# A change to a kernel

A Trainium2 kernel in raw Bass. Each change is traced through the code before it is run; then its result is given, and at the end why.

## The inputs

From the reference program:

~~~python
kernel_name = 'mk_seq_preln_d4_jaxref_r8_a6e85f'
~~~

The reference program's inputs, by name, type and shape:

~~~text
L0_attn_x: float32 [16, 256, 128]
L0_attn_w_qkv: float32 [128, 384]
L0_attn_w_out: float32 [128, 128]
L0_attn_head_scales: float32 [8]
L0_ffn_centroids: float32 [8, 128]
L0_ffn_ln_g: float32 [8, 128]
L0_ffn_ln_b: float32 [8, 128]
L0_ffn_w1: float32 [8, 512, 128]
L0_ffn_b1: float32 [8, 512]
L0_ffn_w2: float32 [8, 128, 512]
L0_ffn_b2: float32 [8, 128]
L1_attn_Wq: float32 [128, 128]
L1_attn_Wk: float32 [128, 128]
L1_attn_Wv: float32 [128, 128]
L1_attn_lq1: float32 [4]
L1_attn_lq2: float32 [4]
L1_attn_lk1: float32 [4]
L1_attn_lk2: float32 [4]
L1_attn_Wo: float32 [128, 128]
L1_attn_bo: float32 [128]
L1_attn_ln1_g: float32 [128]
L1_attn_ln1_b: float32 [128]
L1_attn_ln2_g: float32 [128]
L1_attn_ln2_b: float32 [128]
L1_attn_W1: float32 [512, 128]
L1_attn_b1: float32 [512]
L1_attn_W2: float32 [128, 512]
L1_attn_b2: float32 [128]
L1_ffn_weight: float32 [128, 128]
L1_ffn_bias: float32 [128]
L2_attn_Wq: float32 [128, 128]
L2_attn_Wk: float32 [128, 128]
L2_attn_Wv: float32 [128, 128]
L2_attn_Wo: float32 [128, 128]
L2_attn_bo: float32 [128]
L2_attn_Aq: float32 [16, 128]
L2_attn_Bq: float32 [128, 16]
L2_attn_Ak: float32 [16, 128]
L2_attn_Bk: float32 [128, 16]
L2_attn_Av: float32 [16, 128]
L2_attn_Bv: float32 [128, 16]
L2_attn_Ao: float32 [16, 128]
L2_attn_Bo: float32 [128, 16]
L2_ffn_router_w: float32 [128, 14]
L2_ffn_w1: float32 [14, 128, 256]
L2_ffn_b1: float32 [14, 256]
L2_ffn_w2: float32 [14, 256, 128]
L2_ffn_b2: float32 [14, 128]
L3_attn_Wkqv: float32 [16, 128, 264]
L3_attn_bkqv: float32 [16, 264]
L3_attn_Wp: float32 [128, 128]
L3_attn_bp: float32 [128]
L3_ffn_Wr: float32 [128, 8]
L3_ffn_br: float32 [8]
L3_ffn_W1: float32 [8, 128, 128]
L3_ffn_b1: float32 [8, 128]
L3_ffn_W2: float32 [8, 128, 128]
L3_ffn_b2: float32 [8, 128]
~~~

## The kernel

This version passes the check below. Parts that the changes do not touch are left out, as marked.

~~~python
from contextlib import ExitStack
import numpy as np
import concourse.bass as bass
from concourse import mybir
ALU = mybir.AluOpType
ACT = mybir.ActivationFunctionType
AX = mybir.AxisListType
F32 = mybir.dt.float32
BF16 = mybir.dt.bfloat16
U32 = mybir.dt.uint32
P = 128
SEQS, SEQ_LEN, DIM = 16, 256, 128
SEQ_TILES = SEQ_LEN // P
GROUP_SEQS = 2
TILES = GROUP_SEQS * SEQ_TILES
TOK = TILES * P
GROUPS = SEQS // GROUP_SEQS
BANK = 512
LN_EPS = 1e-5
NEG = -1.0e30
FLT_MAX = float(np.finfo(np.float32).max)
DIFF_HEADS = 16
DIFF_Q = 2 * DIFF_HEADS
DIFF_D = 4
DIFF_V = 8
LAMBDA_INIT = 0.8 - 0.6 * float(np.exp(-0.3))
DIFF_FF = 512
MX_BLOCK = 32
MX_BLOCKS = DIM // MX_BLOCK
MX_MAX = 7.5
MX_MAGIC = 1.5 * 2.0**20
MX_STEP_OF_MAGIC = 1.0 / (1.5 * 2.0**23)
LORA_SCALE = 1.0 / 16
MAX_EXPERTS = 14
class Attention:
    def __init__(self, name, heads, v_depth, score_rows, causal, blocks):
        self.name, self.heads, self.v_depth, self.rows = name, heads, v_depth, score_rows
        self.causal, self.blocks = causal, blocks
        self.units = GROUP_SEQS * heads
class Experts:
    def __init__(self, name, experts, chunks, func):
        self.name, self.n, self.chunks, self.func = name, experts, chunks, func
        self.steps = experts * chunks
GEO = Attention("geo", 8, 16, 17, True, 4)
LORA = Attention("lora", 16, 8, 8, False, 2)
WIDE = Attention("wide", 16, 8, 128, True, 16)
SPLIT_Q = [0, 0, 0, 1, 1, 2]
SPLIT_K = [0, 1, 2, 0, 1, 0]
SPLIT_ROWS = len(SPLIT_Q) * LORA.v_depth
HALF_ROWS = P // 2
MOE0 = Experts("moe0", 8, 4, ACT.Relu)
MOE2 = Experts("moe2", 14, 2, ACT.Gelu)
MOE3 = Experts("moe3", 8, 1, ACT.Relu)
CAPACITY = SEQS * SEQ_LEN // MOE3.n
class Stream:
    def __init__(self, name, bank, turns):
        self.name, self.bank, self.turns = name, bank, turns
    def turn_no(self, turn):
        return self.turns.index(turn) + 1
EARLY = Stream("early", 0, ["geo_in", "geo_out", "moe0_router", "moe0_in", "diff_in", "diff_out", "diff_ff",
                            "mx_in"])
LATE = Stream("late", 4, ["lora_in", "lora_out", "moe2_in", "wide_in", "wide_out", "moe3_router", "moe3_in"])
BLOCK_BANKS = 3
S_BANKS = 2
PT_BANK, O_BANK = 2, 3
TURN_BANK = 2
H_BANKS = 2
SMALL_BANK, Y_BANK = 2, 3
TURN_LAG, VALUES_LAG = 2, 3
RING = 2
OCTET = 8
STRIP = 32
def block_of(at, kt, qt):
    return kt + qt if at.causal else kt * SEQ_TILES + qt
def merged(lengths):
    at, done, order = [0] * len(lengths), [0.0] * len(lengths), []
    totals = [sum(w) for w in lengths]
    while True:
        open_ = [k for k, w in enumerate(lengths) if at[k] < len(w)]
        if not open_:
            return order
        k = min(open_, key=lambda k: (done[k] + lengths[k][at[k]] / 2) / totals[k])
        order.append(k)
        done[k] += lengths[k][at[k]]
        at[k] += 1
def attention_weights(at, blocks):
    unit = 1.8 if at.causal else 2.2
    return ([1.5, 1.0, 1.5] + [1.9] * (blocks // 2) + [1.5] + [3.0] * (2 if at is LORA else 0)
            + [unit] * at.units + [unit] * VALUES_LAG
            + [1.0, 1.5, 1.5, 1.5, 1.0])
def experts_weights(m, router_steps):
    return [1.5, 1.0] + [1.5] * router_steps + [2.1] * m.steps + [2.1, 1.0, 1.0, 1.0]
DIFF_PARTS = [2.2, 2.2, 2.4, 2.2, 0.4, 2.2, 1.1, 2.2, 2.2]
def stretched(*parts):
    return [w * share / sum(weights) for share, weights in parts for w in weights]
WEIGHTS = {
    EARLY: stretched(
        (34, attention_weights(GEO, GEO.blocks) + experts_weights(MOE0, 6) + [1.5, 1.0, 1.5, 1.0, 1.5, 1.5]),
        (37, DIFF_PARTS * (TILES + 1)),
        (29, [1.0, 1.5, 1.5, 2.0, 1.5, 1.0, 1.5, 3.5, 3.5, 3.5, 1.0] + [1.5, 1.0, 6.0, 1.5, 1.5, 1.0])),
    LATE: stretched(
        (29, attention_weights(LORA, LORA.blocks)), (29, experts_weights(MOE2, 5)),
        (29, attention_weights(WIDE, WIDE.blocks)), (13, experts_weights(MOE3, 6))),
}
def sequence_model(nc, a, out):
    ctx = ExitStack()
    with ctx:
        def sb(name, shape, dt=F32):
            return ctx.enter_context(nc.sbuf_tensor(name, shape, dt))
        def sem(name):
            return ctx.enter_context(nc.semaphore(name))
# ... lines 112 to 117 left out
        rank = sb("rank", [P, MAX_EXPERTS])
        minus_half = sb("minus_half", [P, DIFF_HEADS])
        dirs = sb("dirs", [P, GEO.heads, 3])
        geo_raw = sb("geo_raw", [P, 3 * DIM])
        geo_qk = sb("geo_qk", [P, GEO.blocks, 4, 32])
# ... lines 123 to 169 left out
        taken = sb("taken", [P, MOE3.n])
        x, z, zz, aT, stats, mean_var, rstd = {}, {}, {}, {}, {}, {}, {}
        neg_max, probs, probs_T, hidden, yT, v_pad, out_T, inv_sum = {}, {}, {}, {}, {}, {}, {}, {}
        lg, lg_max, is_max, first, chosen, chosen_T, shut_T, gate = {}, {}, {}, {}, {}, {}, {}, {}
        for s in (EARLY, LATE):
            own = lambda name, shape, dt=F32: sb(f"{s.name}_{name}", shape, dt)
            heads = 8 if s is EARLY else 16
            x[s] = own("x", [P, TILES, DIM])
            z[s] = own("z", [P, TILES, DIM])
            zz[s] = own("zz", [P, TILES, DIM])
            aT[s] = own("aT", [P, TOK])
            stats[s] = own("stats", [P, TILES, 6])
            mean_var[s] = own("mean_var", [P, TILES, 2])
            rstd[s] = own("rstd", [P, TILES])
            neg_max[s] = own("neg_max", [P, RING, 2])
            room = own("room", [P, 2 * RING, TOK])
            probs[s] = room[:, 0:RING, :].rearrange("p r (q k) -> p r q k", q=2)
            probs_T[s] = room[:, RING:, :]
            hidden[s] = room[:, 0:4 if s is EARLY else RING, :]
            v_pad[s] = own("v_pad", [P, TILES, heads, STRIP])
            out_T[s] = own("out_T", [P, GROUP_SEQS * heads // OCTET, TOK])
            inv_sum[s] = own("inv_sum", [P, 16, 1])
            yT[s] = zz[s][:, :, :].rearrange("p t d -> p (t d)")
            lg[s] = own("lg", [P, TILES, MAX_EXPERTS])
            lg_max[s] = own("lg_max", [P, TILES, 1])
            is_max[s] = own("is_max", [P, TILES, MAX_EXPERTS])
            first[s] = own("first", [P, TILES, 1])
            chosen[s] = own("chosen", [P, TILES, MAX_EXPERTS])
            chosen_T[s] = out_T[s][0:MAX_EXPERTS, 0, :]
            shut_T[s] = out_T[s][0:MAX_EXPERTS, 1, 0:TOK // 2].bitcast(BF16)
            gate[s] = own("gate", [P, TILES, 1])
        geo_blocks = sb("geo_blocks", [P, GEO.blocks, TOK])
        lora_a, lora_b = z[EARLY][0:16, :, :], zz[EARLY][0:16, :, :]
        bT = geo_blocks[:, 0, :]
        heads_T = sb("heads_T", [P, WIDE.heads, TOK])
        flat = heads_T[:, :, :].rearrange("p b n -> p (b n)")
        stacks = flat[:, 0:4096].bitcast(BF16).rearrange("p (w b n) -> p w b n", w=2, n=TOK)
        parts = flat[:, 4096:4096 + 3 * TOK].bitcast(BF16).rearrange("p (w i n) -> p w i n", w=2, i=3)
# ... lines 208 to 230 left out
        ps = ctx.enter_context(nc.psum_tensor("ps", [P, 8, BANK], F32))
# ... lines 232 to 248 left out
        chain = sem("chain")
        to_turn, turned, turn_kept, var_ready, eps_added, rstd_ready = {}, {}, {}, {}, {}, {}
# ... lines 251 to 309 left out
        LOADED = 16 * len(loads)
        WIDE_HALVES = 2
        HALF = WIDE.heads // WIDE_HALVES
        wide_raw = heads_T[:, 0:2 * 2 * HALF * P // TOK, :].rearrange(
            "p a b -> p (a b)").rearrange("p (b h w c) -> p b h w c", b=2, h=HALF, w=2)
        def chain_of(eng, semaphore):
            counts = {semaphore.name: [semaphore, 0]}
            open_ = []
            def tell(ins, told):
                entry = counts.setdefault(told.name, [told, 0])
                entry[1] += 1
                if entry not in open_:
                    open_.append(entry)
                return ins.then_inc(told, 1)
            def tick(ins):
                return tell(ins, semaphore)
            def settle():
                for told, value in open_:
                    eng.wait_ge(told, value)
                open_.clear()
            def link(ins):
                tick(ins)
                settle()
            return tick, settle, link, tell
        def mx_quantise(dve, link, src, groups, dst):
            n = groups * MX_BLOCK
            amax = mx_amax[:, 0:groups, :]
# ... lines 337 to 355 left out
        with nc.Block() as block:
            @block.sync
            def _(sp):
                for b in range(WIDE_HALVES):
                    sp.dma_start(wide_raw[:, b], a["wide_qk"][:, b]).then_inc(wide_raw_here[b], 16)
                for dst, src in loads:
                    sp.dma_start(dst, src).then_inc(weights_here, 16)
                sp.wait_ge(weights_here, LOADED)
            @block.gpsimd
            def _(pool):
                tick, settle, link, tell = chain_of(pool, const_ready)
                for tile, v in ((ident, 0.0), (ident_bf, 0.0), (causal_neg, NEG), (tri, 1.0),
                                (ones_bf, 1.0), (pick, 0.0), (taken, 0.0), (minus_half, -0.5)):
                    tick(pool.memset(tile[tuple(slice(None) for _ in tile.shape)], v))
                for s in (EARLY, LATE):
                    tick(pool.memset(v_pad[s][:, :, :, :], 0.0))
                for e in range(MAX_EXPERTS):
                    tick(pool.memset(rank[:, e:e + 1], float(MAX_EXPERTS - e)))
                root = float(np.float32(1.0) / np.sqrt(np.float32(3.0)))
                tick(pool.memset(dirs[:, :, :], -root))
                settle()
                for s, at in ((EARLY, GEO), (LATE, LORA)):
                    tick(pool.memset(v_pad[s][:, :, :, at.v_depth:at.v_depth + 1], 1.0))
                by_bit = [dirs[:, 4:8, 0:1],
                          dirs[:, :, 1:2].rearrange("p (x b y) i -> p x b (y i)", b=2, y=2)[:, :, 1, :],
                          dirs[:, :, 2:3].rearrange("p (x b) i -> p x (b i)", b=2)[:, :, 1:2]]
                for v in by_bit:
                    tick(pool.memset(v, root))
                for tile in (ident, ident_bf):
                    tick(pool.affine_select(out=tile[:, :], in_=tile[:, :], compare_op=ALU.not_equal, fill=1.0,
                                            base=0, pattern=[[-1, P]], channel_multiplier=1))
                tick(pool.affine_select(out=causal_neg[:, 0:P], in_=causal_neg[:, 0:P], compare_op=ALU.is_gt,
                                        fill=0.0, base=0, pattern=[[1, P]], channel_multiplier=-1))
                tick(pool.affine_select(out=tri[:, :], in_=tri[:, :], compare_op=ALU.is_ge,
                                        fill=0.0, base=0, pattern=[[1, P]], channel_multiplier=-1))
                tick(pool.affine_select(out=pick[:, :, :], in_=pick[:, :, :], compare_op=ALU.not_equal,
                                        fill=1.0, base=0, pattern=[[-1, MAX_EXPERTS], [0, P]],
                                        channel_multiplier=1))
                settle()
            CONST = 12 + MAX_EXPERTS + 1 + 3 + 2 + 3
            @block.tensor
            def _(pe):
                pe.wait_ge(weights_here, LOADED)
                for h in range(WIDE.heads):
                    b, i = divmod(h, HALF)
                    if i == 0:
                        pe.wait_ge(wide_raw_here[b], 16)
                    if h >= 4:
                        pe.wait_ge(wide_kept, h - 3)
                    q_T, k_T = wide_raw[:, b, i, 0, :], wide_raw[:, b, i, 1, :]
                    pe.matmul(ps[:, h % 4, 0:P], q_T, k_T, start=True, stop=True)
                    pe.matmul(ps[:, h % 4, P:P + 1], k_T, wide_bq[:, h:h + 1], start=True, stop=True)\
                        .then_inc(wide_ready, 1)
                for i in range(4):
                    mm = pe.matmul(ps[:, 4, i * P:(i + 1) * P], lora_a[:, i, :], lora_b[:, i, :],
                                   start=True, stop=True)
                mm.then_inc(lora_mixed, 1)
                for e in range(MOE0.n):
                    for c in range(MOE0.chunks):
                        mm = pe.matmul(ps[:, 5, e * 4 + c:e * 4 + c + 1], m0_w1[:, e, c * P:(c + 1) * P],
                                       m0_b[:, e:e + 1], start=True, stop=True)
                mm.then_inc(ln_bias_ready, 1)
                pe.wait_ge(const_ready, CONST)
                pe.wait_ge(mx_w_ready, 1)
                pe.transpose(ps[:, 6, 0:P], mx_w[:, :], ident[:, :]).then_inc(mx_w_turned, 1)
            @block.scalar
            def _(act):
                act.wait_ge(lam_ready, 1)
                act.activation(lam_exp[:, :], lam_sum[:, :], ACT.Exp).then_inc(lam_exped, 1)
            @block.vector
            def _(dve):
                tick, settle, link, tell = chain_of(dve, prep_chain)
                tick(dve.memset(geo_qk[:, :, :, :], 0.0))
                dve.wait_ge(weights_here, LOADED)
                dve.wait_ge(const_ready, CONST)
                raw = geo_raw[:, 0:2 * DIM].rearrange("p (b j d) -> p b j d", b=4, j=4)
                settle()
                tick(dve.tensor_scalar(geo_qk[:, 0:2, :, 0:16], raw[:, 0:2], 0.25, None, ALU.mult))
                tick(dve.tensor_copy(geo_qk[:, 2:4, :, 0:16], raw[:, 2:4]))
                heads_raw = geo_raw[:, 0:2 * DIM].rearrange("p (w h d) -> p w h d", w=2, h=GEO.heads)
                for w in range(2):
                    tick(dve.tensor_tensor(geo_tmp[:, w * 8:(w + 1) * 8, :], heads_raw[:, w, :, 0:3],
                                           dirs[:, :, :], ALU.mult))
                settle()
                link(dve.tensor_reduce(geo_dot[:, :], geo_tmp[:, :, :], AX.X, ALU.add))
                link(dve.tensor_tensor(geo_dot[:, 0:8], geo_dot[:, 0:8], head_scales[:, :], ALU.mult))
                tick(dve.tensor_copy(geo_qk[:, :, :, 16], geo_dot[:, :].rearrange("p (b j) -> p b j", b=4)))
                lam_v = lams[:, :, :].rearrange("p (i k) d -> p i k d", i=2)
                link(dve.tensor_tensor(lam_tmp[:, :, :], lam_v[:, :, 0, :], lam_v[:, :, 1, :], ALU.mult))
                dve.tensor_reduce(lam_sum[:, :], lam_tmp[:, :, :], AX.X, ALU.add).then_inc(lam_ready, 1)
                tick(dve.tensor_scalar(diff_w[:, 0:DIM], diff_w[:, 0:DIM], DIFF_D**-0.5, None, ALU.mult))
                tick(dve.tensor_scalar(diff_wo[:, :], diff_wo[:, :], 1.0 - LAMBDA_INIT, None, ALU.mult))
                dve.wait_ge(lam_exped, 1)
                link(dve.tensor_tensor(neg_lam[:, :], lam_exp[:, 1:2], lam_exp[:, 0:1], ALU.subtract))
                tick(dve.tensor_scalar(neg_lam[:, :], neg_lam[:, :], LAMBDA_INIT, None, ALU.subtract))
                blocks = mx_w[:, :].rearrange("p (g k) -> p g k", k=MX_BLOCK)
                mx_quantise(dve, link, blocks, MX_BLOCKS, blocks).then_inc(mx_w_ready, 1)
                for h in range(WIDE.heads):
                    dve.wait_ge(wide_ready, h + 1)
                    tick(dve.tensor_scalar(wide_m[:, h, :], ps[:, h % 4, 0:P], DIM**-0.5, None, ALU.mult))
                    dve.tensor_scalar(wide_c[:, h:h + 1], ps[:, h % 4, P:P + 1], DIM**-0.5, None, ALU.mult)\
                        .then_inc(wide_kept, 1)
                dve.wait_ge(lora_mixed, 1)
                link(dve.scalar_tensor_tensor(out=lora_w[:, :, :], in0=ps[:, 4, :].rearrange(
                    "p (i c) -> p i c", i=4), scalar=LORA_SCALE, in1=lora_w[:, :, :],
                    op0=ALU.mult, op1=ALU.add))
                tick(dve.tensor_scalar(lora_w[:, 0, :], lora_w[:, 0, :], float(LORA.v_depth)**-0.5, None, ALU.mult))
                dve.wait_ge(ln_bias_ready, 1)
                tick(dve.tensor_tensor(m0_b1[:, :], ps[:, 5, 0:MOE0.steps], m0_b1[:, :], ALU.add))
                for e in range(MOE0.n):
                    tick(dve.tensor_scalar(m0_w1[:, e, :], m0_w1[:, e, :], m0_g[:, e:e + 1], None, ALU.mult))
                dve.wait_ge(mx_w_turned, 1)
                tick(dve.tensor_copy(mx_wT[:, :], ps[:, 6, 0:P]))
                settle()
        def take_steps(streams, programs):
            for k in merged([WEIGHTS[s] for s in streams]):
                next(programs[k])
            for program in programs:
                assert next(program, None) is None, "a program has more steps than weights"
        def steps(n):
            for _ in range(n):
                yield
        def group_block(block, streams, load_from, store_to):
            @block.sync
            def _(sp):
                if EARLY in streams:
                    sp.dma_start(x[EARLY][:, :, :], load_from).then_inc(x_here, 16)
                    sp.wait_ge(x_here, 16)
                if LATE in streams:
                    sp.wait_ge(result_sent, 16)
                    sp.sem_clear(result_sent)
                    sp.sem_inc(result_free, 1)
                    for w, order in ((0, SPLIT_Q), (1, SPLIT_K)):
                        sp.wait_ge(parts_ready, w + 1)
                        for j, i in enumerate(order):
                            for half in range(2):
                                lo = half * HALF_ROWS + j * LORA.v_depth
                                sp.dma_start(
                                    stacks[lo:lo + LORA.v_depth, w, :, :],
                                    parts[half * HALF_ROWS:(half + 1) * HALF_ROWS, w, i, :])\
                                    .then_inc(stacks_here, 16)
                    sp.wait_ge(x_done, 1)
                    sp.dma_start(store_to, result[:, :, :]).then_inc(result_sent, 16)
            @block.tensor
            def _(pe):
                def turn(s, name, src, bank=TURN_BANK):
                    pe.wait_ge(to_turn[s], s.turn_no(name))
                    for t in range(TILES):
                        mm = pe.transpose(ps[:, s.bank + bank, t * P:(t + 1) * P], src[:, t, :], ident[:, :])
                    mm.then_inc(turned[s], 1)
                def is_kept(s, name):
                    pe.wait_ge(turn_kept[s], s.turn_no(name))
                def token_major(bank, left_T, right, n=P):
                    for t in range(TILES):
                        mm = pe.matmul(ps[:, bank, t * n:(t + 1) * n], left_T[:, t * P:(t + 1) * P], right,
                                       start=True, stop=True)
                    return mm
                def attention(s, at, in_name, weight_of, v_right, q_of, k_of, out_name, out_weight):
                    sig = lambda what: sems[at, what]
                    B = s.bank
# ... lines 516 to 573 left out
                    if at is not LORA:
                        pe.wait_ge(sig("block_kept_act"), at.blocks // 2)
                        pe.wait_ge(sig("block_kept_dve"), at.blocks // 2)
                    pe.wait_ge(sig("v_kept"), 1)
                    if at is LORA:
# ... lines 579 to 603 left out
                def turn_chosen(s, m):
                    pe.wait_ge(sems[m, "chosen_ready"], 1)
                    for t in range(TILES):
                        mm = pe.transpose(ps[0:m.n, s.bank + SMALL_BANK, t * P:(t + 1) * P],
                                          chosen[s][:, t, 0:m.n], ident[:, :])
                    mm.then_inc(sems[m, "chosen_turned"], 1)
                def experts(s, m, in_T, w1_of, w2_of, b2):
                    sig = lambda what: sems[m, what]
                    B = s.bank
                    pe.wait_ge(sig("shut_ready"), 1)
                    def second(n):
                        pe.wait_ge(sig("h_kept"), n + 1)
                        pe.matmul(ps[:, B + Y_BANK, :], w2_of(n), hidden[s][:, n % RING, :],
                                  start=(n == 0), stop=False).then_inc(sig("h_used"), 1)
                    for n in range(m.steps + 1):
                        if n >= 2:
                            second(n - 2)
                        if n < m.steps:
                            pe.matmul(ps[:, B + n % H_BANKS, :], w1_of(n), in_T[:, :], start=True, stop=False)
                            pe.matmul(ps[:, B + n % H_BANKS, :], pick[0:m.n, n // m.chunks, :],
                                      shut_T[s][0:m.n, :], start=False, stop=True).then_inc(sig("h_ready"), 1)
                        else:
                            second(n - 1)
                            pe.matmul(ps[:, B + Y_BANK, :], b2, chosen_T[s][0:m.n, :], start=False, stop=True)\
                                .then_inc(sig("y_ready"), 1)
                        yield
                    yield
                    pe.wait_ge(sig("y_kept"), 1)
                    for t in range(TILES):
                        mm = pe.transpose(ps[:, B + SMALL_BANK, t * P:(t + 1) * P], yT[s][:, t * P:(t + 1) * P],
                                          ident[:, :])
                    mm.then_inc(sig("y_back"), 1)
                    yield
                    yield
                def early():
                    s, B = EARLY, EARLY.bank
                    rows = lambda h: slice(STRIP * (h % 4), STRIP * (h % 4) + GEO.rows)
                    yield from attention(
                        s, GEO, "geo_in", lambda b: geo_qk[:, b, :, :].rearrange("p j d -> p (j d)"),
                        geo_raw[:, 2 * DIM:], lambda h: geo_blocks[rows(h), h // 4, :],
                        lambda h: geo_blocks[rows(h), 2 + h // 4, :], "geo_out", geo_wo[:, :])
                    yield from steps(2)
                    turn(s, "moe0_router", z[s])
                    yield
                    yield
                    is_kept(s, "moe0_router")
                    token_major(B + SMALL_BANK, aT[s], cent[:, :], MOE0.n).then_inc(sems[MOE0, "logits_ready"], 1)
                    turn(s, "moe0_in", zz[s], bank=0)
                    yield
                    yield
                    turn_chosen(s, MOE0)
                    yield
                    yield
                    is_kept(s, "moe0_in")
                    yield from experts(s, MOE0, bT, lambda n: m0_w1[:, n // 4, (n % 4) * P:(n % 4 + 1) * P],
                                       lambda n: m0_w2[:, n, :], m0_b2[:, :])
                    def qkv(t):
                        if t >= 2:
                            pe.wait_ge(qkv_used, t - 1)
                        pe.matmul(ps[:, B + 3 * (t % 2), 0:3 * DIM], aT[s][:, t * P:(t + 1) * P], diff_w[:, :],
                                  start=True, stop=True).then_inc(qkv_ready, 1)
                    yield from steps(4)
                    turn(s, "diff_in", zz[s])
                    yield
                    is_kept(s, "diff_in")
                    qkv(0)
                    qkv(1)
                    yield
                    for t in range(TILES + 1):
                        if 2 <= t < TILES:
                            qkv(t)
# ... lines 675 to 681 left out
                    yield from steps(2)
                    turn(s, "diff_ff", zz[s])
                    yield
                    is_kept(s, "diff_ff")
                    for c in range(DIFF_FF // P):
                        if c >= 2:
                            pe.wait_ge(dh_kept, c - 1)
                        pe.matmul(ps[:, B + c % 2, :], diff_w1[:, c * P:(c + 1) * P], aT[s][:, :],
                                  start=True, stop=True).then_inc(dh_ready, 1)
                        if c % 2:
                            yield
# ... lines 693 to 754 left out
            def _(act):
                def keep_turn(s, name, dst, bank=TURN_BANK, gain=None, bias=None):
                    act.wait_ge(turned[s], s.turn_no(name))
                    src = ps[:, s.bank + bank, :]
                    if gain is None:
                        ins = act.activation(dst, src, ACT.Copy)
                    else:
                        ins = act.activation(dst, src, ACT.Identity, bias=bias, scale=gain)
                    ins.then_inc(turn_kept[s], 1)
                def attention(s, at, in_name, dst_of, out_name, bias_of=None):
                    sig = lambda what: sems[at, what]
                    B = s.bank
                    yield from steps(2)
                    keep_turn(s, in_name, aT[s][:, :])
                    yield
                    for b in range(0, at.blocks, 2):
                        act.wait_ge(sig("block_ready"), b + 1)
                        if at is LORA:
                            act.activation(parts[:, 0, 0, :], ps[:, B, :], ACT.Copy).then_inc(high_kept, 1)
                            act.wait_ge(sig("block_ready"), 2)
                            act.activation(parts[:, 1, 0, :], ps[:, B + 1, :], ACT.Copy).then_inc(high_kept, 1)
                            yield
                            continue
                        if bias_of is None:
                            ins = act.activation(dst_of(b), ps[:, B + b % BLOCK_BANKS, :], ACT.Copy)
                        else:
                            ins = act.activation(dst_of(b), ps[:, B + b % BLOCK_BANKS, :], ACT.Identity, bias=bias_of(b))
                        ins.then_inc(sig("block_kept_act"), 1)
                        yield
                    yield
                    if at is LORA:
                        yield from steps(2)
                    width = (3 if at.causal else 4) * P
                    for n in range(at.units + VALUES_LAG):
                        k = n - TURN_LAG
                        if 0 <= k < at.units and at is not GEO:
                            act.wait_ge(sig("probs_turned"), k + 1)
                            if k >= RING:
                                act.wait_ge(sig("pv_done"), k - RING + 1)
                            act.activation(probs_T[s][:, k % RING, 0:width], ps[:, B + PT_BANK, 0:width], ACT.Copy)\
                                .then_inc(sig("probs_T_kept"), 1)
                        last = n - VALUES_LAG
                        if last >= 0 and last % OCTET == OCTET - 1:
                            act.wait_ge(sig("pv_done"), last + 1)
                            act.activation(out_T[s][:, last // OCTET, :], ps[:, B + O_BANK, :], ACT.Copy)\
                                .then_inc(sig("out_T_kept"), 1)
                        if n < at.units:
                            act.wait_ge(sig("max_ready"), n + 1)
                            if n >= RING:
                                act.wait_ge(sig("probs_turned"), n - RING + 1)
                            for qt in range(SEQ_TILES):
                                w = (qt + 1) * P if at.causal else SEQ_LEN
                                ins = act.activation(
                                    probs[s][:, n % RING, qt, 0:w],
                                    ps[:, B + n % S_BANKS, qt * SEQ_LEN:qt * SEQ_LEN + w], ACT.Exp,
                                    bias=neg_max[s][:, n % RING, qt:qt + 1])
                            ins.then_inc(sig("probs_ready"), 1)
                        yield
                    yield
                    yield
                    keep_turn(s, out_name, aT[s][:, :])
                    yield
                    yield
                    yield
                def logit_exps(m):
                    act.wait_ge(sems[m, "logit_max"], 1)
                    act.activation(lg_exp[:, :, 0:m.n], lg_exp[:, :, 0:m.n], ACT.Exp)\
                        .then_inc(sems[m, "exp_ready"], 1)
                def experts(s, m, b1_of):
                    for n in range(m.steps + 1):
                        if n < m.steps:
                            act.wait_ge(sems[m, "h_ready"], n + 1)
                            if n >= RING:
                                act.wait_ge(sems[m, "h_used"], n - RING + 1)
                            act.activation(hidden[s][:, n % RING, :], ps[:, s.bank + n % H_BANKS, :], m.func,
                                           bias=b1_of(n)).then_inc(sems[m, "h_kept"], 1)
                        yield
                    yield from steps(3)
                def early():
                    s = EARLY
                    yield from attention(s, GEO, "geo_in", lambda b: geo_blocks[:, b, :], "geo_out")
                    yield from steps(2)
                    keep_turn(s, "moe0_router", aT[s][:, :])
                    yield
                    yield
                    keep_turn(s, "moe0_in", bT, bank=0)
                    yield
                    yield
                    act.wait_ge(sems[MOE0, "logit_max"], 1)
                    act.activation(gate[s][:, :, :], gate[s][:, :, :], ACT.Exp, scale=-1.0)\
                        .then_inc(sems[MOE0, "exp_ready"], 1)
                    yield
                    yield
                    yield from experts(s, MOE0, lambda n: m0_b1[:, n:n + 1])
                    yield from steps(4)
                    keep_turn(s, "diff_in", aT[s][:, :], gain=diff_cols[:, 0:1], bias=diff_cols[:, 1:2])
                    yield
                    def keep_k(t):
                        act.wait_ge(qkv_ready, t + 1)
                        act.activation(diff_k[:, t % 2, :], ps[:, s.bank + 3 * (t % 2), DIM:2 * DIM], ACT.Copy)\
                            .then_inc(dk_kept, 1)
                    keep_k(0)
                    keep_k(1)
                    yield
                    for t in range(TILES + 1):
                        if 2 <= t < TILES:
                            keep_k(t)
                        yield from steps(7)
                        if t < TILES:
                            act.wait_ge(dscores_ready, t + 1)
                            if t >= 1:
                                act.wait_ge(dprobs_used, t)
                            act.activation(dprobs.rearrange("p i j -> p (i j)"),
                                           ps[:, s.bank + 1:s.bank + 3, :].rearrange("p b n -> p (b n)"), ACT.Exp)\
                                .then_inc(dexp_ready, 1)
                        yield from steps(len(DIFF_PARTS) - 7)
                    yield from steps(2)
                    keep_turn(s, "diff_out", aT[s][:, :])
                    yield
                    yield from steps(3)
                    keep_turn(s, "diff_ff", aT[s][:, :], gain=diff_cols[:, 2:3], bias=diff_cols[:, 3:4])
                    yield
                    for c in range(DIFF_FF // P):
                        act.wait_ge(dh_ready, c + 1)
                        act.activation(hidden[s][:, c, :], ps[:, s.bank + c % 2, :], ACT.Relu,
                                       bias=diff_b1[:, c:c + 1]).then_inc(dh_kept, 1)
                        if c % 2:
                            yield
                    yield from steps(2)
                    yield from steps(3)
                    keep_turn(s, "mx_in", aT[s][:, :])
                    yield
                    yield from steps(2)
                def late():
# ... lines 889 to 907 left out
                    yield
                    yield
                    keep_turn(s, "moe3_in", aT[s][:, :])
                    yield
                    yield from experts(s, MOE3, lambda n: m3_b1[:, n:n + 1])
                take_steps(streams, [early() if s is EARLY else late() for s in streams])
            @block.gpsimd
            def _(pool):
                tick, settle, link, tell = chain_of(pool, pool_chain)
                def inverse_roots(s):
                    norms[s] += 1
                    k = norms[s]
                    pool.wait_ge(var_ready[s], k)
                    pool.tensor_scalar(rstd[s][:, :], mean_var[s][:, :, 1], LN_EPS, None, ALU.add)\
                        .then_inc(eps_added[s], 1)
                    pool.wait_ge(eps_added[s], k)
                    pool.tensor_tensor(rstd[s][:, :], rstd[s][:, :], minus_half[:, 0:TILES], ALU.pow)\
                        .then_inc(rstd_ready[s], 1)
                norms = {EARLY: 0, LATE: 0}
                def attention(s, at):
                    inverse_roots(s)
                    yield from steps(3 + at.blocks // 2 + 1 + (2 if at is LORA else 0) + at.units + VALUES_LAG + 5)
                def early():
                    s = EARLY
                    yield from attention(s, GEO)
                    inverse_roots(s)
                    yield from steps(2)
                    inverse_roots(s)
                    yield from steps(3 + 3 + MOE0.steps + 1 + 3)
                    inverse_roots(s)
                    yield from steps(2)
                    inverse_roots(s)
                    yield from steps(4)
                    for t in range(TILES + 1):
                        yield from steps(4)
                        if t >= 1:
                            diff_weights(t - 1)
                        yield from steps(len(DIFF_PARTS) - 5)
                        if t < TILES:
                            diff_sums(t)
                        if t >= 1:
                            diff_roots(t - 1)
                        yield
                    yield from steps(4)
                    inverse_roots(s)
                    yield from steps(7)
                    inverse_roots(s)
                    yield from steps(6)
                def sum_halves(src, dst, told):
                    n = src.shape[-1] // 2
                    while n > 1:
                        link(pool.tensor_tensor(src[:, :, 0:n], src[:, :, 0:n], src[:, :, n:2 * n], ALU.add))
                        n //= 2
                    tell(pool.tensor_tensor(dst, src[:, :, 0:1], src[:, :, 1:2], ALU.add), told)
                def diff_sums(t):
                    pool.wait_ge(dexp_ready, t + 1)
                    settle()
                    link(pool.tensor_tensor(dhalves[:, :, :], dprobs[:, :, 0:DIFF_HEADS], dprobs[:, :, DIFF_HEADS:],
                                            ALU.add))
                    sum_halves(dhalves, dsum[:, :].unsqueeze(2), dsum_ready)
                def diff_weights(t):
# ... lines 969 to 979 left out
                    settle()
                    tell(pool.tensor_tensor(dw[:, 2], dw[:, 0], dw[:, 1], ALU.add), dw_ready)
                def diff_roots(t):
                    pool.wait_ge(dout_ready, t + 1)
                    settle()
                    link(pool.tensor_tensor(dsq[:, :], dout[:, t, :], dout[:, t, :], ALU.mult))
                    sum_halves(dsq[:, :].rearrange("p (a e) -> p a e", e=DIFF_V), dms[:, :, :], pool_chain)
                    settle()
                    link(pool.tensor_scalar(dms[:, :, 0], dms[:, :, 0], 1.0 / DIFF_V, LN_EPS, ALU.mult, ALU.add))
                    tell(pool.tensor_tensor(dms[:, :, 0], dms[:, :, 0], minus_half[:, :], ALU.pow), drms_ready)
                def late():
                    s = LATE
                    yield from attention(s, LORA)
                    inverse_roots(s)
                    yield from steps(2 + 2 + 3 + MOE2.steps + 1 + 3)
                    yield from attention(s, WIDE)
                    inverse_roots(s)
                    yield from steps(2 + 2 + 4 + MOE3.steps + 1 + 3)
                take_steps(streams, [early() if s is EARLY else late() for s in streams])
            @block.vector
            def _(dve):
                tick, settle, link, tell = chain_of(dve, chain)
                norms = {EARLY: 0, LATE: 0}
                def norm(s, src, dst, name=None):
                    settle()
                    for t in range(TILES):
                        tick(dve.bn_stats(stats[s][:, t, :], src[:, t, :]))
                    settle()
                    for t in range(TILES):
                        tell(dve.bn_aggr(mean_var[s][:, t, :], stats[s][:, t, :]),
                             var_ready[s] if t == TILES - 1 else chain)
                    yield
                    norms[s] += 1
                    dve.wait_ge(rstd_ready[s], norms[s])
                    settle()
                    for t in range(TILES):
                        ins = dve.tensor_scalar(dst[:, t, :], src[:, t, :], mean_var[s][:, t, 0:1],
                                                rstd[s][:, t:t + 1], ALU.subtract, ALU.mult)
                        tell(ins, to_turn[s] if name and t == TILES - 1 else chain)
                def tokens(bank):
                    return ps[:, bank, :].rearrange("p (t d) -> p t d", t=TILES)
                def row(tile, n=DIM):
                    return tile[:, 0:n].unsqueeze(1).broadcast_to([P, TILES, n])
                def attention(s, at, in_name, dst_of, bias_of=None, v_bias=None, out_bias=None):
                    sig = lambda what: sems[at, what]
                    B = s.bank
                    yield from norm(s, x[s], z[s], in_name)
                    yield
                    yield
                    for b in range(1, at.blocks, 2):
                        dve.wait_ge(sig("block_ready"), b + 1)
                        if at is LORA:
                            yield
                            continue
                        if bias_of is None:
                            ins = dve.tensor_copy(dst_of(b), ps[:, B + b % BLOCK_BANKS, :])
                        else:
                            ins = dve.tensor_scalar(dst_of(b), ps[:, B + b % BLOCK_BANKS, :], bias_of(b), None, ALU.add)
                        ins.then_inc(sig("block_kept_dve"), 1)
                        yield
                    dve.wait_ge(sig("v_ready"), 1)
                    for t in range(TILES):
# ... lines 1042 to 1045 left out
                        else:
                            ins = dve.tensor_tensor(dst, v, v_bias[:, :].rearrange("p (h d) -> p h d", h=at.heads),
                                                    ALU.add)
                    ins.then_inc(sig("v_kept"), 1)
                    yield
                    if at is LORA:
# ... lines 1052 to 1060 left out
                    for n in range(at.units + VALUES_LAG):
                        if n < at.units:
# ... lines 1063 to 1065 left out
                            dve.tensor_reduce(neg_max[s][:, n % RING, :], ps[:, B + n % S_BANKS, :].rearrange(
                                "p (q k) -> p q k", q=2), AX.X, ALU.max, negate=True).then_inc(sig("max_ready"), 1)
                        k = n - TURN_LAG
                        if 0 <= k < at.units and at is GEO:
# ... lines 1070 to 1101 left out
                    yield
                def choose(s, m, bias=None):
                    dve.wait_ge(sems[m, "logits_ready"], 1)
                    settle()
                    raw = ps[:, s.bank + SMALL_BANK, 0:TILES * m.n].rearrange("p (t e) -> p t e", t=TILES)
                    lv, eq, one = lg[s][:, :, 0:m.n], is_max[s][:, :, 0:m.n], chosen[s][:, :, 0:m.n]
                    wide = [P, TILES, m.n]
                    if bias is None:
                        link(dve.tensor_copy(lv, raw))
                    else:
                        link(dve.tensor_tensor(lv, raw, row(bias, m.n), ALU.add))
                    link(dve.tensor_reduce(lg_max[s][:, :, 0], lv, AX.X, ALU.max))
                    link(dve.tensor_tensor(eq, lv, lg_max[s][:, :, :].broadcast_to(wide), ALU.is_equal))
                    link(dve.tensor_tensor(eq, eq, rank[:, MAX_EXPERTS - m.n:].unsqueeze(1).broadcast_to(wide),
                                           ALU.mult))
                    link(dve.tensor_reduce(first[s][:, :, 0], eq, AX.X, ALU.max))
                    tell(dve.tensor_tensor(one, eq, first[s][:, :, :].broadcast_to(wide), ALU.is_equal),
                         sems[m, "chosen_ready"])
                    if m is not MOE0:
                        dve.tensor_tensor(lg_exp[:, :, 0:m.n], lv, lg_max[s][:, :, :].broadcast_to(wide),
                                          ALU.subtract).then_inc(sems[m, "logit_max"], 1)
                def gate_of_max(s, m):
                    dve.wait_ge(sems[m, "exp_ready"], 1)
                    settle()
                    link(dve.tensor_reduce(gate[s][:, :, 0], lg_exp[:, :, 0:m.n], AX.X, ALU.add))
                    link(dve.reciprocal(gate[s][:, :, :], gate[s][:, :, :]))
                def shut(s, m):
                    dve.wait_ge(sems[m, "chosen_turned"], 1)
                    turned_choice = ps[0:m.n, s.bank + SMALL_BANK, :]
                    tick(dve.tensor_copy(chosen_T[s][0:m.n, :], turned_choice))
                    tell(dve.tensor_scalar(shut_T[s][0:m.n, :], turned_choice, -1.0, -NEG, ALU.add, ALU.mult),
                         sems[m, "shut_ready"])
                def experts(s, m):
                    yield from steps(m.steps + 1)
                    dve.wait_ge(sems[m, "y_ready"], 1)
                    dve.tensor_copy(yT[s][:, :], ps[:, s.bank + Y_BANK, :]).then_inc(sems[m, "y_kept"], 1)
                    yield
                    yield
                    dve.wait_ge(sems[m, "y_back"], 1)
                    settle()
                    if m is MOE3:
                        dve.wait_ge(result_free, 1)
                    for t in range(TILES):
                        ins = dve.scalar_tensor_tensor(out=(result if m is MOE3 else x[s])[:, t, :], in0=tokens(s.bank + SMALL_BANK)[:, t, :],
                                                       scalar=gate[s][:, t, 0:1], in1=x[s][:, t, :],
                                                       op0=ALU.mult, op1=ALU.add)
                        tell(ins, x_done if m is MOE3 and t == TILES - 1 else chain)
                    yield
                def early():
                    s, B = EARLY, EARLY.bank
                    dve.wait_ge(x_here, 16)
                    yield from attention(s, GEO, "geo_in", lambda b: geo_blocks[:, b, :])
                    yield from norm(s, x[s], z[s], "moe0_router")
                    yield
                    yield from norm(s, z[s], zz[s], "moe0_in")
                    yield
                    yield
                    choose(s, MOE0)
                    dve.tensor_copy(gate[s][:, :, :], lg_max[s][:, :, :]).then_inc(sems[MOE0, "logit_max"], 1)
                    yield
                    tick(dve.tensor_tensor(x[s][:, :, :], x[s][:, :, :], z[s][:, :, :], ALU.add))
                    yield
                    shut(s, MOE0)
                    dve.wait_ge(sems[MOE0, "exp_ready"], 1)
                    link(dve.tensor_scalar(gate[s][:, :, :], gate[s][:, :, :], 1.0, None, ALU.add))
                    link(dve.reciprocal(gate[s][:, :, :], gate[s][:, :, :]))
                    yield
                    yield from experts(s, MOE0)
                    yield from norm(s, x[s], z[s])
                    yield
                    yield from norm(s, z[s], zz[s], "diff_in")
                    tick(dve.tensor_tensor(conn[:, :, :], z[s][:, :, :], row(diff_bo), ALU.add))
                    yield
                    yield
                    yield
                    def diff_products(t, quarters):
                        k = diff_k[:, t % 2, :].rearrange("p (j d) -> p j d", d=DIFF_D).unsqueeze(1)
                        q = ps[:, B + 3 * (t % 2), 0:DIM].rearrange("p (i d) -> p i d", d=DIFF_D)
                        n = DIFF_Q // 4
                        shape = [P, n, DIFF_Q, DIFF_D]
# ... lines 1182 to 1219 left out
                    def diff_scale(t):
                        dve.wait_ge(drms_ready, t + 1)
                        ov = dout[:, t, :].rearrange("p (a e) -> p a e", e=DIFF_V)
                        settle()
                        tell(dve.tensor_tensor(ov, ov, dms[:, :, :].broadcast_to([P, DIFF_HEADS, DIFF_V]), ALU.mult),
                             to_turn[s] if t == TILES - 1 else chain)
# ... lines 1226 to 1334 left out
        def next_turn():
            nc.sync.sem_clear(range(group_first.num, group_last.num + 1))
            nc.all_engine_barrier()
# ... lines 1338 to 1349 left out
_OUTS = [((16, 256, 128), 'float32')]
# ... lines 1351 to 1395 left out
def kernel(**inputs):
# ... lines 1397 to 1400 left out
    for name, v in lay_out(inputs).items():
        arrays[f"in_{name}_dram"] = v
        args[name] = nc.dram_tensor(f"in_{name}_dram", v.shape, mybir.dt.from_np(v.dtype), kind="ExternalInput").ap()
    shape, dtype = _OUTS[0]
    out = nc.dram_tensor("out_0_dram", shape, mybir.dt.from_np(np.dtype(dtype)), kind="ExternalOutput").ap()
# ... lines 1406 to 1409 left out
~~~

## The check

Each version is built for the chip and then run in the instruction-level simulator with its race detector on. The run must end, and the outputs must be finite and agree with the reference within bounds. A version can fail by a data race, a semaphore race, a deadlock, NaN or inf, wrong values, a read of memory that it has not written, or a refusal by the build. The simulator fills memory that was never written with NaN and refuses most reads of bytes that still belong to an earlier tile.

## Change 1, to the kernel above

~~~diff
--- before.py
+++ after.py
@@ -95,7 +95,7 @@
     return [w * share / sum(weights) for share, weights in parts for w in weights]
 WEIGHTS = {
     EARLY: stretched(
-        (34, attention_weights(GEO, GEO.blocks) + experts_weights(MOE0, 6) + [1.5, 1.0, 1.5, 1.0, 1.5, 1.5]),
+        (34, attention_weights(GEO, GEO.blocks) + experts_weights(MOE0, 5) + [1.5, 1.0, 1.5, 1.5]),
         (37, DIFF_PARTS * (TILES + 1)),
         (29, [1.0, 1.5, 1.5, 2.0, 1.5, 1.0, 1.5, 3.5, 3.5, 3.5, 1.0] + [1.5, 1.0, 6.0, 1.5, 1.5, 1.0])),
     LATE: stretched(
@@ -180,7 +180,7 @@
             aT[s] = own("aT", [P, TOK])
             stats[s] = own("stats", [P, TILES, 6])
             mean_var[s] = own("mean_var", [P, TILES, 2])
-            rstd[s] = own("rstd", [P, TILES])
+            rstd[s] = own("rstd", [P, 2, TILES])
             neg_max[s] = own("neg_max", [P, RING, 2])
             room = own("room", [P, 2 * RING, TOK])
             probs[s] = room[:, 0:RING, :].rearrange("p r (q k) -> p r q k", q=2)
@@ -645,7 +645,6 @@
                     yield from steps(2)
                     turn(s, "moe0_router", z[s])
                     yield
-                    yield
                     is_kept(s, "moe0_router")
                     token_major(B + SMALL_BANK, aT[s], cent[:, :], MOE0.n).then_inc(sems[MOE0, "logits_ready"], 1)
                     turn(s, "moe0_in", zz[s], bank=0)
@@ -662,7 +661,7 @@
                             pe.wait_ge(qkv_used, t - 1)
                         pe.matmul(ps[:, B + 3 * (t % 2), 0:3 * DIM], aT[s][:, t * P:(t + 1) * P], diff_w[:, :],
                                   start=True, stop=True).then_inc(qkv_ready, 1)
-                    yield from steps(4)
+                    yield from steps(2)
                     turn(s, "diff_in", zz[s])
                     yield
                     is_kept(s, "diff_in")
@@ -836,7 +835,6 @@
                     yield from steps(2)
                     keep_turn(s, "moe0_router", aT[s][:, :])
                     yield
-                    yield
                     keep_turn(s, "moe0_in", bT, bank=0)
                     yield
                     yield
@@ -846,7 +844,7 @@
                     yield
                     yield
                     yield from experts(s, MOE0, lambda n: m0_b1[:, n:n + 1])
-                    yield from steps(4)
+                    yield from steps(2)
                     keep_turn(s, "diff_in", aT[s][:, :], gain=diff_cols[:, 0:1], bias=diff_cols[:, 1:2])
                     yield
                     def keep_k(t):
@@ -914,29 +912,31 @@
             @block.gpsimd
             def _(pool):
                 tick, settle, link, tell = chain_of(pool, pool_chain)
-                def inverse_roots(s):
+                def inverse_roots(s, twice=False):
                     norms[s] += 1
-                    k = norms[s]
-                    pool.wait_ge(var_ready[s], k)
-                    pool.tensor_scalar(rstd[s][:, :], mean_var[s][:, :, 1], LN_EPS, None, ALU.add)\
+                    pool.wait_ge(var_ready[s], norms[s])
+                    pool.tensor_scalar(rstd[s][:, 0, :], mean_var[s][:, :, 1], LN_EPS, None, ALU.add)\
                         .then_inc(eps_added[s], 1)
-                    pool.wait_ge(eps_added[s], k)
-                    pool.tensor_tensor(rstd[s][:, :], rstd[s][:, :], minus_half[:, 0:TILES], ALU.pow)\
-                        .then_inc(rstd_ready[s], 1)
+                    added[s] += 1
+                    if twice:
+                        pool.tensor_scalar(rstd[s][:, 1, :], mean_var[s][:, :, 1], 1.0 + LN_EPS, LN_EPS**2,
+                                           ALU.mult, ALU.add).then_inc(eps_added[s], 1)
+                        added[s] += 1
+                    pool.wait_ge(eps_added[s], added[s])
+                    n = TILES * (2 if twice else 1)
+                    roots = rstd[s][:, :, :].rearrange("p k t -> p (k t)")[:, 0:n]
+                    pool.tensor_tensor(roots, roots, minus_half[:, 0:n], ALU.pow).then_inc(rstd_ready[s], 1)
                 norms = {EARLY: 0, LATE: 0}
+                added = {EARLY: 0, LATE: 0}
                 def attention(s, at):
                     inverse_roots(s)
                     yield from steps(3 + at.blocks // 2 + 1 + (2 if at is LORA else 0) + at.units + VALUES_LAG + 5)
                 def early():
                     s = EARLY
                     yield from attention(s, GEO)
-                    inverse_roots(s)
-                    yield from steps(2)
-                    inverse_roots(s)
-                    yield from steps(3 + 3 + MOE0.steps + 1 + 3)
-                    inverse_roots(s)
-                    yield from steps(2)
-                    inverse_roots(s)
+                    inverse_roots(s, twice=True)
+                    yield from steps(2 + 5 + MOE0.steps + 1 + 3)
+                    inverse_roots(s, twice=True)
                     yield from steps(4)
                     for t in range(TILES + 1):
                         yield from steps(4)
@@ -1000,7 +1000,7 @@
             def _(dve):
                 tick, settle, link, tell = chain_of(dve, chain)
                 norms = {EARLY: 0, LATE: 0}
-                def norm(s, src, dst, name=None):
+                def norm(s, src, dst, name=None, again=None, again_name=None):
                     settle()
                     for t in range(TILES):
                         tick(dve.bn_stats(stats[s][:, t, :], src[:, t, :]))
@@ -1012,10 +1012,12 @@
                     norms[s] += 1
                     dve.wait_ge(rstd_ready[s], norms[s])
                     settle()
-                    for t in range(TILES):
-                        ins = dve.tensor_scalar(dst[:, t, :], src[:, t, :], mean_var[s][:, t, 0:1],
-                                                rstd[s][:, t:t + 1], ALU.subtract, ALU.mult)
-                        tell(ins, to_turn[s] if name and t == TILES - 1 else chain)
+                    parts = [(0, dst, name)] + ([(1, again, again_name)] if again is not None else [])
+                    for k, to, turned_as in sorted(parts, key=lambda part: part[2] is None):
+                        for t in range(TILES):
+                            ins = dve.tensor_scalar(to[:, t, :], src[:, t, :], mean_var[s][:, t, 0:1],
+                                                    rstd[s][:, k, t:t + 1], ALU.subtract, ALU.mult)
+                            tell(ins, to_turn[s] if turned_as and t == TILES - 1 else chain)
                 def tokens(bank):
                     return ps[:, bank, :].rearrange("p (t d) -> p t d", t=TILES)
                 def row(tile, n=DIM):
@@ -1151,9 +1153,8 @@
                     s, B = EARLY, EARLY.bank
                     dve.wait_ge(x_here, 16)
                     yield from attention(s, GEO, "geo_in", lambda b: geo_blocks[:, b, :])
-                    yield from norm(s, x[s], z[s], "moe0_router")
-                    yield
-                    yield from norm(s, z[s], zz[s], "moe0_in")
+                    yield from norm(s, x[s], z[s], "moe0_router", zz[s], "moe0_in")
+                    yield
                     yield
                     yield
                     choose(s, MOE0)
@@ -1167,9 +1168,8 @@
                     link(dve.reciprocal(gate[s][:, :, :], gate[s][:, :, :]))
                     yield
                     yield from experts(s, MOE0)
-                    yield from norm(s, x[s], z[s])
-                    yield
-                    yield from norm(s, z[s], zz[s], "diff_in")
+                    yield from norm(s, x[s], z[s], None, zz[s], "diff_in")
+                    settle()
                     tick(dve.tensor_tensor(conn[:, :, :], z[s][:, :, :], row(diff_bo), ALU.add))
                     yield
                     yield
~~~

### Trace

1. The hunks in diff order.
- `WEIGHTS[EARLY]`: `experts_weights(MOE0, 6)` becomes 5 router steps, and the tail of six entries becomes four.
- `rstd[s]`: `[P, TILES]` becomes `[P, 2, TILES]`, from 16 to 32 bytes per partition and stream.
- PE `early`: one `yield` after the `moe0_router` turn goes, and `steps(4)` before `diff_in` becomes `steps(2)`.
- ACT `early`: the same two places.
- Pool `inverse_roots`: a `twice` form fills row 1 of `rstd`. It touches `eps_added` and `rstd_ready`, with a new count `added`.
- Pool `early`: four calls become two, with new step counts.
- DVE `norm`: gains `again`, `again_name` and a sorted list of outputs. It touches `z`, `zz`, `to_turn` and `chain`.
- DVE `early`: two pairs of norms become one each, with a `settle()` before `conn`.

2. Is the merged formula right? With v the variance and e = `LN_EPS`, the first norm scales by (v+e)^-1/2. Its output has mean 0 and variance v/(v+e). The second scale is (v/(v+e)+e)^-1/2, and the product is (v + e(v+e))^-1/2 = (v(1+e) + e²)^-1/2. The code computes `mean_var * (1.0 + LN_EPS) + LN_EPS**2` and then `ALU.pow` with -0.5. This agrees, apart from rounding near 1e-7. `z` keeps its old formula, so the router logits do not move.

3. Do the step counts still match? `take_steps` calls `next` once per weight, so too few yields would raise. The weights lose 1 + 2 = 3.
- PE and ACT each lose 1 + 2 = 3.
- Pool had 2 + 42 + 2 = 46 steps from the first merged call to the `steps(4)`; now 2+5+32+1+3 = 43, minus 3.
- DVE had 1+1+1+2 = 5 yields before `choose`, now 1+1+2 = 4. Before `conn` it had 1+1+1 = 3, now 1. That is minus 3.
All four engines agree.

4. Do the engines meet in an order that can finish? Count steps from the end of GEO attention.
- Step 0: DVE statistics and Pool roots. Step 1: DVE writes `z`, then `zz`.
- Step 2: PE turns `moe0_router`, ACT keeps it. Step 3: PE waits for that keep, writes the logits, then turns `moe0_in` into bank 0; ACT keeps it in `bT`.
- Step 4: DVE `choose`. Step 5: PE `turn_chosen`, ACT exp, DVE `x += z`. Step 6: DVE `shut`. Step 7: experts on all.
Experts take 33 + 3 = 36 steps, so step 43 holds the next statistics and roots, 44 holds `zz`, `z` and `conn`, 45 the `diff_in` turn, 46 `qkv(0)` and `qkv(1)`, and 47 starts the diff loop on every engine. The weights give 7 + 36 + 4 = 47 entries too. Every wait looks back to an earlier step or to an acyclic partner in the same one. All engines use the same merged list, so the two streams cannot cross each other.

5. Can the new interleaving disturb the hand-over between streams? `stretched` normalises each part to its share, and the first part still has share 34. The positions of the diff and mx parts, and the ends of both programs, stay where they were. Only steps inside the first 34 shift against LATE. The printed buffers of the two streams there are separate, with waits inside each stream. The left-out parts of `attention`, `early` and `late` cannot be checked.

6. Semaphore counts in `inverse_roots`. For EARLY, GEO adds 1, so `added` = 1. The moe0 call adds two, and the wait is `eps_added` ≥ 3. The diff call adds two, wait ≥ 5, and the next plain call waits ≥ 6. Both additions must land before the wait passes, so `pow` cannot start early. This matters because the Trainium skill's GPSIMD page says consecutive Pool instructions are not a barrier between cores; the wait is there. `rstd_ready` rises once per call, and both DVE `norms` and Pool `norms` lose two, so GEO waits 1, moe0 2, diff 3.

7. Are the operands legal and written? `roots` covers 8 contiguous fp32 values in the twice form and 4 otherwise; `minus_half` has 16 columns set at preparation. Row 1 is written by the second `tensor_scalar` before `pow`, and DVE reads row 1 only with `again`, after `rstd_ready`. LATE never reads row 1. All operands lie in SBUF, legal for Pool. The scalars `rstd[s][:, k, t:t+1]` are `[P, 1]`.

8. Can Pool overwrite `rstd` or DVE overwrite `mean_var` too early? The next call waits `var_ready`, raised after `norm`'s opening `settle()`, which waits for the previous applications on `chain` and `to_turn`. The next `bn_aggr` follows `rstd_ready`, which follows both Pool reads of `mean_var`. Both directions are ordered.

9. `to_turn` now rises twice in one norm. `moe0_router` is turn 3 and `moe0_in` turn 4; the stable sort leaves `z` first, so 3 means `z` is done and 4 means `zz`. The PSUM page calls the VectorE queue strict FIFO, and both increments ride DVE instructions. In the diff call the key puts `zz` first (`diff_in`, turn 5), then `z` on `chain`. The names match the turn order.

10. What waits went with the removed norms? The old second norm began with `settle()`. In the moe0 place, `choose` has its own `settle()` before `x += z`, covering reads of `x` for `zz` and writes of `z`. In the diff place, `conn` reads `z` in the same step, and the added `settle()` closes that read.

11. `zz` is written earlier: who still reads it? In moe0, the attention result has already come back to DVE through PE and ACT before `x` is normalised. In diff, `yT` shares `zz`, and PE's turn of `yT` ended before `dve.wait_ge(sems[m, "y_back"], 1)`. Bank 2 for the `diff_in` turn was read by the combine, whose ticks the opening `settle()` waits for before `to_turn`. Bank 0 for `moe0_in` is reached only after turn 4.

12. Nothing found fails. The riskiest new access is DVE's read of `z` for `conn` directly after its write, closed by the added `settle()`; next is Pool's `pow` over both rows, closed by `pool.wait_ge(eps_added[s], added[s])`. The remaining doubt lies in left-out lines that might index `rstd` in its old shape. The forecast is a pass.

Verdict before the run: it passes the check (chance of passing: 91 in 100).

### Result

The version passed the check.

## Why change 1 passed

A near version failed with a data race:

~~~text
RaceCondition: Single-core race (core 0)
READ(early_z) without proper synchronization with prior op WRITE(early_z) which is DVE instruction #174, but this READ is only synchronized with DVE instructions through #169.
Prior Instruction I-1408 : DVE TensorScalarPtr out=[dt.float32@early_z_set:[[512, 128], [1, 128]]] in=[dt.float32@early_x_set:[[512, 128], [1, 128]], dt.float32@early_mean_var_set:[[8, 128], [1, 1]], dt.float32@early_rstd_set:[[8, 128], [1, 1]]] op0=AluOpType.subtract reverse0=False op1=AluOpType.mult reverse1=False apply_transpose=False is_tensor_scalar_addr=False is_scalar_tensor_tensor=False is_tensor_tensor_scan=False negate_second_output=False  update:S[chain]++1
[cut]
~~~

From that version to this one:

~~~diff
--- before.py
+++ after.py
@@ -1170,4 +1170,5 @@
                     yield from experts(s, MOE0)
                     yield from norm(s, x[s], z[s], None, zz[s], "diff_in")
+                    settle()
                     tick(dve.tensor_tensor(conn[:, :, :], z[s][:, :, :], row(diff_bo), ALU.add))
                     yield
~~~

The easiest break is in the diff place. The one remaining call, `norm(s, x[s], z[s], None, zz[s], "diff_in")`, sorts the named output first, so DVE writes four `zz` tiles and then four `z` tiles on `chain`, and the `conn` instruction reads all of `z` next. In the old code the second `norm` opened with `settle()`, which stood between the `z` writes and that read. The removed call took that wait with it; the added `settle()` replaces it.

The near version lacks only this line. Its message names a `READ(early_z)` against DVE #174, a `TensorScalarPtr` writing one `early_z` tile from `early_x`, `early_mean_var` and `early_rstd` and updating `chain`. The read was ordered only through #169, likely the point reached by the last `settle()` inside `norm`. The reader is not printed; `conn` is the likely one, since its line directly follows the only differing line.

The message applies the rule, and the Trainium skill's VectorE page agrees: DRAIN does not make a same-engine read-after-write safe. In the moe0 place, `choose` calls `settle()` before `x[s]` adds `z[s]`.

On a chip. No chip run of this version is shown, and a pass in the simulator leaves that open.

The trace in hindsight. The forecast was right. Step 10 decided it: it listed the waits that left with the removed norms and closed the `conn` read with the added `settle()`; the near run fails without that line. The page cited in step 6 does not fit its case: it warns of reads of partitions that a different core wrote, and here every operand spans the same 128 partitions, so each core reads what it wrote itself. Recounted: 46 to 43 Pool steps, 47 weights, `eps_added` waits of 1, 3, 5 and 6, and turns 3, 4 and 5 all agree with the code. Step 9 rests on in-order DVE completion, while the cited page states only a strict FIFO queue. Steps 5 and 11 rest partly on left-out `attention` lines. The pass settles, for the simulator only, step 12's doubt over left-out uses of `rstd` and step 5's over the new interleaving.

To carry over. When two DVE passes are merged into one, list the waits the removed pass carried, and check that each later read or overwrite on the same engine of what the passes wrote, and each later overwrite of what they read, still has a covering semaphore wait or an explicit drain in between.
